# Gated cross-attention and feed-forward layer with low-rank experts, batched in groups

A Trainium2 kernel in raw Bass, and a series of changes to it. Each change is traced through the code, then its result is given.

The 64 batches form 32 groups of two, and each of the five engine programs walks the same `group` sequence: groups 0 to 2 as separate calls, then further groups with two to a trip of a `Fori`, then a tail. One tensor, vector, scalar or gpsimd `group(g, ...)` call mixes the attention of group g, the feed-forward part of group g - 1 and the preparation of group g + 1, selected by `attn`, `ffn` and `nxt`. The sync program loads `X`, `CT` and `MR` two groups ahead into halves chosen by parity and stores the halves of `Y`. Matmul results sit in PSUM banks such as `i_bank[0]` and `i_bank[1]`, which the scalar engine reads for a high part and the vector engine reads for a low part. All ordering between engines comes from semaphores that count upward, and inside `group` the thresholds are computed from the group number or from `half`.

## The inputs

The reference program's inputs, by name, type and shape:

~~~text
x: float32 [64, 128, 256]
ctx_1024: float32 [64, 128, 256]
mask_Bx1x1xS2_bk0: bool [64, 1, 1, 128]
g_xattn: float32 [1]
g_ffn: float32 [1]
L0_xattn_Wq: float32 [256, 256]
L0_xattn_Wk: float32 [256, 256]
L0_xattn_Wv: float32 [256, 256]
L0_xattn_Wo: float32 [256, 256]
L0_xattn_rel_bias: float32 [16, 32]
L0_ffn_wi_w: float32 [1024, 256]
L0_ffn_wo_w: float32 [256, 1024]
L0_ffn_lora_As: float32 [8, 16, 256]
L0_ffn_lora_Bs: float32 [8, 1024, 16]
L0_ffn_top_k_indices: int32 [2]
L0_ffn_top_k_values: float32 [2]
~~~

## The kernel

This version passes the check below. Parts that the changes do not touch are left out, as marked.

~~~python
from contextlib import ExitStack
import concourse.bass as bass
import numpy as np
from concourse import mybir
F32 = mybir.dt.float32
F32R = mybir.dt.float32r
BF16 = mybir.dt.bfloat16
U8 = mybir.dt.uint8
I32 = mybir.dt.int32
ALU = mybir.AluOpType
ACT = mybir.ActivationFunctionType
AX_X = mybir.AxisListType.X
P = 128
NBATCH, SEQ, D = 64, 128, 256
H, DK = 16, 16
DFF, RANK, TOPK = 1024, 16, 2
NBUCKET = 32
GB = 2
GT = GB * SEQ
NG = NBATCH // GB
DC = D // P
FCH = DFF // P
FB = FCH // 2
NBANK = 4
BIG = 1e30
EPS = 1e-5
LOOPS = (NG - 4) // 2
def bucket_one_hot():
    rel = np.arange(-(SEQ - 1), SEQ)
    half = NBUCKET // 2
    exact = half // 2
    dist = np.abs(rel)
    far = exact + (
        np.log(np.maximum(dist, 1).astype(np.float32) / np.float32(exact))
        / np.float32(np.log(SEQ / exact))
        * np.float32(half - exact)
    ).astype(np.int32)
    bucket = (rel > 0) * half + np.where(dist < exact, dist, np.minimum(far, half - 1))
    table = np.zeros((NBUCKET, 2 * SEQ), np.float32)
    table[bucket, np.arange(rel.size)] = 1.0
    return table
def flamingo_layer(nc, x, ctx_t, mask, g_attn, g_ffn, wq_t, wk_t, wv_t, wo_t, rel_bias_t, wi_t, wf_t,
                   lora_a_t, lora_b_t, top_idx, top_val, one_hot, parity_cols, flip_col,
                   bias_scratch, mask_scratch, out):
    x_v = x.rearrange("(g b) t d -> g t b d", b=GB)
    out_v = out.rearrange("(g b) t d -> g t b d", b=GB)
    ctx_v = ctx_t.rearrange("(c p) (g t) -> g p c t", p=P, t=GT)
    mask_v = mask_scratch.rearrange("(g b) k -> g (b k)", b=GB)
    with ExitStack() as stack:
        def sb(name, shape, dt=F32):
            return stack.enter_context(nc.sbuf_tensor(name, shape, dt))
        def bank(name):
            return stack.enter_context(nc.psum_tensor(name, [P, 512], F32))
        def sem(name):
            return stack.enter_context(nc.semaphore(name))
        ident = sb("ident", [P, P])
        ones_row = sb("ones_row", [P, P], BF16)
        gates = sb("gates", [P, 4])
        tanh_g = sb("tanh_g", [P, 2])
        neg_half = sb("neg_half", [P, GB])
# ... lines 61 to 77 left out
        X = sb("X", [P, 2, GB, D])
        X1 = sb("X1", [P, 2, GB, D])
        Y = sb("Y", [P, 2, GB, D])
        XN = sb("XN", [P, GB, D])
        XT = (sb("XT_hi", [P, DC, GT], F32R), sb("XT_lo", [P, DC, GT], F32R))
        CT = sb("CT", [P, 2, DC, GT])
        CTX = (sb("CTX_hi", [P, DC, GT], F32R), sb("CTX_lo", [P, DC, GT], F32R))
        Q = (sb("Q_hi", [P, DC, GT], F32R), sb("Q_lo", [P, DC, GT], F32R))
        K = (sb("K_hi", [P, DC, GB, 2, SEQ], F32R), sb("K_lo", [P, DC, GB, 2, SEQ], F32R))
        V = sb("V", [P, GB, H, 2 * DK])
        MR = sb("MR", [P, 2, GB, SEQ], BF16)
        T = sb("T", [P, GB, H, SEQ])
        PT = sb("PT", [P, NBANK, 512])
        low = sb("low", [P, GB, H])
        low_part = sb("low_part", [P, GB, H])
        row_sum = sb("row_sum", [P, GB, H])
        recip = sb("recip", [P, GB, H])
        recip_wide = sb("recip_wide", [P, GB, H, DK])
        R = sb("R", [P, DC, SEQ])
        O = sb("O", [P, DC, GT])
        OS = (sb("O_hi", [P, DC, GT], F32R), sb("O_lo", [P, DC, GT], F32R))
        stats = sb("stats", [P, GB, 6])
        gate_cell = sb("gate_cell", [P, 1])
        mv = sb("mv", [P, GB, 2])
        var_eps = sb("var_eps", [P, GB])
        rstd = sb("rstd", [P, GB])
        U = sb("U", [P, GT], F32R)
        u_tmp = sb("u_tmp", [P, GT], F32R)
        r1 = sb("r1", [P, 2, 512])
        t2 = sb("t2", [P, 2, 512])
        hf = sb("hf", [P, 2, 512])
        HS = (sb("H_hi", [P, FCH, GT], F32R), sb("H_lo", [P, FCH, GT], F32R))
        s_bank = [bank("s0"), bank("s1")]
        p_bank = [bank("p0"), bank("p1")]
        o_bank = bank("o")
# ... lines 113 to 127 left out
        bias_ready = sem("bias_ready")
        mask_conv = sem("mask_conv")
        mask_stored = sem("mask_stored")
        tanh_ready = sem("tanh_ready")
# ... lines 132 to 134 left out
        ctx_loaded = [sem("ctx_loaded0"), sem("ctx_loaded1")]
        mask_loaded = [sem("mask_loaded0"), sem("mask_loaded1")]
        out_stored = [sem("out_stored0"), sem("out_stored1")]
        s_done = sem("s_done")
        t_done = sem("t_done")
# ... lines 140 to 188 left out
        PARTS = ((1, 0), (0, 1), (0, 0))
# ... lines 190 to 196 left out
        def _(sp):
# ... lines 198 to 211 left out
            for e in range(TOPK):
                which = sp.value_load(idx_sb[0:1, e:e + 1], min_val=0, max_val=lora_a_t.shape[0] - 1)
                sp.dma_start(la_raw[:, :, e, :],
                             lora_a_t[bass.ds(which, 1), :, :].rearrange("e (c p) r -> p (e c) r", p=P)
                             ).then_inc(setup_lora, 16)
                for r in range(4):
                    row = 2 * RANK * r + RANK * e
                    sp.dma_start(ls_raw[row:row + RANK, :],
                                 lora_b_t[bass.ds(which, 1), :, :].rearrange("e r f -> (e r) f")
                                 ).then_inc(setup_lora, 16)
                    if e == 0:
                        sp.dma_start(l0_raw[row:row + RANK, :],
                                     lora_b_t[bass.ds(which, 1), :, :].rearrange("e r f -> (e r) f")
                                     ).then_inc(setup_lora, 16)
            sp.wait_ge(mask_conv, 1)
            sp.dma_start(mask_scratch, mask_bf[:, :]).then_inc(mask_stored, 16)
            sp.wait_ge(mask_stored, 16)
            def load_mask(g, par):
                for j in range(4):
                    sp.dma_start(MR[32 * j:32 * j + 1, par, :, :].rearrange("p b k -> p (b k)").bitcast(F32),
                                 mask_v[bass.ds(g, 1), :].bitcast(F32)).then_inc(mask_loaded[par], 16)
            load_mask(0, 0)
            load_mask(1, 1)
            def group(g, par, half, load, store):
                if not isinstance(g, int):
                    g = sp.snap(g)
                if load:
                    sp.wait_ge(ctx_hi, g + 1)
                    sp.wait_ge(ctx_lo, g + 1)
                    sp.dma_start(CT[:, par, :, :], ctx_v[g + 2] if isinstance(g, int)
                                 else ctx_v[bass.ds(g + 2, 1)].rearrange("g p c t -> p (g c) t")
                                 ).then_inc(ctx_loaded[par], 16)
                    sp.wait_ge(s_done, 8 * g + 8)
                    load_mask(g + 2, par)
                    sp.wait_ge(x1_done, g + 1)
                    sp.dma_start(X[:, par, :, :], x_v[g + 2] if isinstance(g, int)
                                 else x_v[bass.ds(g + 2, 1)].rearrange("g t b d -> t (g b) d")
                                 ).then_inc(x_loaded[par], 16)
                if store:
                    sp.wait_ge(y_evac, g)
                    sp.dma_start(out_v[g - 1] if isinstance(g, int)
                                 else out_v[bass.ds(g - 1, 1)].rearrange("g t b d -> t (g b) d"),
                                 Y[:, 1 - par, :, :]).then_inc(out_stored[1 - par], 16)
            group(0, 0, 0, True, False)
            group(1, 1, 0, True, True)
            group(2, 0, 1, True, True)
            with sp.Fori(0, LOOPS - 1) as i:
                group(2 * i + 3, 1, i + 1, True, True)
                group(2 * i + 4, 0, i + 2, True, True)
            group(NG - 3, 1, None, True, True)
            group(NG - 2, 0, None, False, True)
            group(NG - 1, 1, None, False, True)
            group(NG, 0, None, False, True)
            sp.wait_ge(out_stored[0], 16 * (NG // 2))
            sp.wait_ge(out_stored[1], 16 * (NG // 2))
        @block.gpsimd
        def _(pool):
            nc.gpsimd.memset(l0_raw, 0.0).then_inc(zeroed, 2)
            nc.gpsimd.memset(ls_raw, 0.0).then_inc(zeroed, 2)
            nc.gpsimd.memset(ident[:, :], 1.0).then_inc(pool_setup, 1)
            nc.gpsimd.memset(ones_row[:, :], 1.0).then_inc(pool_setup, 1)
# ... lines 273 to 278 left out
            def inverse_deviation(n):
                pool.wait_ge(mv_done, n)
                nc.gpsimd.tensor_tensor(var_eps[:, :], mv[:, :, 1], eps_col[:, :], ALU.add).then_inc(eps_done, 1)
                pool.wait_ge(eps_done, n)
                nc.gpsimd.tensor_tensor(rstd[:, :], var_eps[:, :], neg_half[:, :], ALU.pow
                                        ).then_inc(rstd_done, 1)
            def context_low(g, par):
                pool.wait_ge(ctx_hi, g + 1)
                nc.gpsimd.tensor_tensor(CTX[1][:, :, :], CT[:, par, :, :], CTX[0][:, :, :].bitcast(F32),
                                        ALU.subtract).then_inc(ctx_lo, 1)
            def hidden_low(g, n):
                k = 4 * g + n
                pool.wait_ge(h_hi, k + 1)
                nc.gpsimd.tensor_tensor(HS[1][:, 2 * n:2 * n + 2, :], hf[:, n % 2, :].rearrange(
                    "p (f t) -> p f t", f=2), HS[0][:, 2 * n:2 * n + 2, :].bitcast(F32), ALU.subtract
                ).then_inc(h_lo, 1)
            def group(g, par, half, attn, ffn, nxt):
                if ffn:
                    for n in range(2):
                        hidden_low(g - 1, n)
                if nxt:
                    inverse_deviation(2 * g + 2)
                    context_low(g + 1, 1 - par)
                if ffn:
                    for n in range(2, 4):
                        hidden_low(g - 1, n)
                if attn:
                    pool.wait_ge(o_hi, g + 1)
                    nc.gpsimd.tensor_tensor(OS[1][:, :, :], O[:, :, :], OS[0][:, :, :].bitcast(F32),
                                            ALU.subtract).then_inc(o_lo, 1)
                    inverse_deviation(2 * g + 3 if nxt else 2 * g + 2)
            inverse_deviation(1)
            context_low(0, 0)
            group(0, 0, 0, True, False, True)
            group(1, 1, 0, True, True, True)
            group(2, 0, 1, True, True, True)
            with pool.Fori(0, LOOPS) as i:
                group(2 * i + 3, 1, i + 1, True, True, True)
                group(2 * i + 4, 0, i + 2, True, True, True)
            group(NG - 1, 1, (NG - 1) // 2, True, True, False)
            group(NG, 0, NG // 2, False, True, False)
        @block.scalar
        def _(act):
            for dst, src in ((gates[:, 0:1], g_attn), (gates[:, 1:2], g_ffn), (gates[:, 2:3], top_val[0:1]),
                             (gates[:, 3:4], top_val[1:2])):
                act.dma_start(dst, src.rearrange("(a b) -> a b", a=1).broadcast_to([P, 1])).then_inc(tanh_ready, 16)
            act.dma_start(parity[:, :], parity_cols).then_inc(tanh_ready, 16)
            act.dma_start(flip[:, :], flip_col).then_inc(tanh_ready, 16)
            act.dma_start(wi_raw, wi_t.rearrange("(c p) f -> p c f", p=P)).then_inc(setup_wi, 16)
            act.dma_start(wf_raw, wf_t.rearrange("(f p) d -> p f d", p=P)).then_inc(setup_wf, 16)
            def context_high(g, par, half):
                act.wait_ge(ctx_loaded[par], 16 * (half + 1))
                if not (isinstance(g, int) and g == 0):
                    act.wait_ge(v_done, g)
                act.activation(CTX[0][:, :, :], CT[:, par, :, :], ACT.Copy).then_inc(ctx_hi, 1)
            def projections(g):
                act.wait_ge(xt_done, g + 1)
                act.activation(XT[0][:, :, :], i_bank[0][:, :].rearrange("p (c t) -> p c t", c=DC),
                               ACT.Copy).then_inc(xt_hi, 1)
                act.wait_ge(q_done, g + 1)
                act.activation(Q[0][:, :, :], i_bank[1][:, :].rearrange("p (c t) -> p c t", c=DC),
                               ACT.Copy).then_inc(q_hi, 1)
            def keys_high(g):
                act.wait_ge(k_done, g + 1)
                for odd in range(2):
                    act.activation(K[0][:, :, :, odd, :].rearrange("p c b k -> p (c b) k"),
                                   i_bank[0][:, :].rearrange("p (a k) -> p a k", k=SEQ),
                                   ACT.Copy, scale=parity[:, odd:odd + 1]).then_inc(k_hi, 1)
            def exps(g, b, first, last):
                for h in range(first, last):
                    act.activation(T[:, b, h, :], T[:, b, h, :], ACT.Exp, bias=low[:, b, h:h + 1], scale=-1.0,
                                   accum_out=row_sum[:, b, h:h + 1]).then_inc(exp_done, 1)
            def wait_low(g, b):
                act.wait_ge(low_done, 2 * g + b + 1)
            def relu_first(g, n):
                k = 4 * g + n
                act.wait_ge(f1_done, k + 1)
                if not (isinstance(g, int) and k < 2):
                    act.wait_ge(h_done, k - 1 if n >= 2 else 4 * g)
                act.activation(r1[:, n % 2, :], i_bank[n % 2][:, :], ACT.Relu).then_inc(relu1, 1)
            def hidden_high(g, n):
                k = 4 * g + n
                act.wait_ge(h_done, k + 1)
                act.activation(HS[0][:, 2 * n:2 * n + 2, :], hf[:, n % 2, :].rearrange("p (f t) -> p f t", f=2),
                               ACT.Copy).then_inc(h_hi, 1)
            def probs(g, b, n):
                k = 8 * g + 4 * b + n
                act.wait_ge(pt_done, k + 1)
                if not (isinstance(g, int) and k < 4):
                    act.wait_ge(av_done, k - 3)
                act.activation(PT[:, n, :], p_bank[n % 2][:, :], ACT.Copy).then_inc(pt_evac, 1)
            def spread(g, b):
                act.wait_ge(r_done, 2 * g + b + 1)
                act.activation(R[:, :, :], o_bank[:, 256:512].rearrange("p (c t) -> p c t", c=DC),
                               ACT.Copy).then_inc(r_evac, 1)
            def group(g, par, half, attn, ffn, nxt):
                if ffn:
                    act.wait_ge(u_done, g)
                    act.activation(U[0:64, :], y_bank[0:64, 0:GT], ACT.Copy).then_inc(u_hi, 1)
                    act.activation(u_tmp[64:128, :], y_bank[64:128, 0:GT], ACT.Copy).then_inc(u_hi, 1)
                if attn:
                    wait_low(g, 0)
                    exps(g, 0, 0, 4)
                if ffn:
                    relu_first(g - 1, 0)
                if attn:
                    exps(g, 0, 4, 8)
                if ffn:
                    relu_first(g - 1, 1)
                    hidden_high(g - 1, 0)
                if attn:
                    exps(g, 0, 8, 14)
                if ffn:
                    relu_first(g - 1, 2)
                    hidden_high(g - 1, 1)
                if attn:
                    exps(g, 0, 14, 16)
                if nxt:
                    context_high(g + 1, 1 - par, half + par)
                if ffn:
                    relu_first(g - 1, 3)
                    hidden_high(g - 1, 2)
                if attn:
                    wait_low(g, 1)
                    for n in range(4):
                        probs(g, 0, n)
                        exps(g, 1, 2 * n, 2 * n + 2)
                if ffn:
                    hidden_high(g - 1, 3)
                if attn:
                    spread(g, 0)
                if nxt:
                    projections(g + 1)
                if attn:
                    exps(g, 1, 8, 16)
                    for n in range(4):
                        probs(g, 1, n)
                    spread(g, 1)
                if nxt:
                    keys_high(g + 1)
                if attn:
                    act.wait_ge(o_norm, 2 * g + 2)
                    act.activation(OS[0][:, :, :], O[:, :, :], ACT.Copy).then_inc(o_hi, 1)
                    act.wait_ge(xt2_done, g + 1)
                    act.activation(XT[0][:, :, :], i_bank[1][:, :].rearrange("p (c t) -> p c t", c=DC),
                                   ACT.Copy).then_inc(xt2_hi, 1)
# ... lines 425 to 441 left out
            act.dma_start(bias_scratch, bias_row[:, :].unsqueeze(1).broadcast_to([H, SEQ, 2 * SEQ])
                          ).then_inc(bias_stored, 16)
            act.wait_ge(bias_stored, 16)
            for c in range(DC):
                for odd in range(2):
                    src = bass.AP(bias_scratch.tensor, (8 * c + odd) * SEQ * 2 * SEQ + SEQ - 1,
                                  [[2 * SEQ - 1, SEQ], [2 * SEQ * 2 * SEQ, 4], [1, SEQ]])
                    act.dma_start(neg_bias[:, 8 * c + 4 * odd:8 * c + 4 * odd + 4, :], src
                                  ).then_inc(bias_ready, 16)
            projections(0)
            keys_high(0)
            group(0, 0, 0, True, False, True)
            group(1, 1, 0, True, True, True)
            group(2, 0, 1, True, True, True)
            with act.Fori(0, LOOPS) as i:
                group(2 * i + 3, 1, i + 1, True, True, True)
                group(2 * i + 4, 0, i + 2, True, True, True)
            group(NG - 1, 1, (NG - 1) // 2, True, True, False)
            group(NG, 0, NG // 2, False, True, False)
        @block.vector
        def _(dve):
            def split_low(dst, raw):
                nc.vector.tensor_tensor(dst[1][:, :, :], raw, dst[0][:, :, :].bitcast(F32), ALU.subtract
                                        ).then_inc(split_lo, 1)
            def scores(g, b):
                for j in range(NBANK + 1):
                    if j < NBANK:
                        k = 8 * g + 4 * b + j
                        dve.wait_ge(s_done, k + 1)
                        if j == 0 and not (isinstance(g, int) and g == 0):
                            dve.wait_ge(pt_done, 8 * g + 4 * b - 4)
                        nc.vector.tensor_tensor(
                            T[:, b, j::4, :], neg_bias[:, j::4, :],
                            s_bank[j % 2][:, :].rearrange("p (h k) -> p h k", h=4), ALU.subtract
                        ).then_inc(t_done, 1)
                    if j >= 1:
                        k = 8 * g + 4 * b + j - 1
                        dve.wait_ge(t_done, k + 1)
                        last = nc.vector.tensor_reduce(low[:, b, j - 1::4], T[:, b, j - 1::4, :], AX_X, ALU.min)
                last.then_inc(low_done, 1)
            def reciprocal(g, b):
                dve.wait_ge(exp_done, 32 * g + 16 * b + 16)
                for c in range(DC):
                    last = nc.vector.reciprocal(
                        recip[:, b, 8 * c:8 * c + 8].rearrange("p (j odd) -> p odd j", odd=2),
                        row_sum[:, b, 8 * c:8 * c + 8].rearrange("p (odd j) -> p odd j", odd=2))
                last.then_inc(recip_small, 1)
                dve.wait_ge(recip_small, 2 * g + b + 1)
                nc.vector.tensor_copy(recip_wide[:, b, :, :],
                                      recip[:, b, :].unsqueeze(2).broadcast_to([P, H, DK])
                                      ).then_inc(recip_done, 1)
            def normalise(g, b):
                dve.wait_ge(r_evac, 2 * g + b + 1)
                dve.wait_ge(av_done, 8 * g + 4 * b + 4)
                if b == 0 and not (isinstance(g, int) and g == 0):
                    dve.wait_ge(o_hi, g)
                    dve.wait_ge(o_lo, g)
                nc.vector.tensor_tensor(
                    O[:, :, b * SEQ:(b + 1) * SEQ], R[:, :, :],
                    o_bank[:, 0:256].rearrange("p (c t) -> p c t", c=DC), ALU.mult).then_inc(o_norm, 1)
            def layernorm_stats(src, n):
                for b in range(GB):
                    nc.vector.bn_stats(stats[:, b, :], src[:, b, :]).then_inc(stat_done, 1)
                dve.wait_ge(stat_done, GB * n)
                nc.vector.memset(gate_cell[:, :], 0.0)
                for b in range(GB):
                    last = nc.vector.bn_aggr(mv[:, b, :], stats[:, b, :])
                last.then_inc(mv_done, 1)
            def layernorm_apply(src, n, done):
                dve.wait_ge(rstd_done, n)
                for b in range(GB):
                    nc.vector.tensor_scalar(XN[:, b, :], src[:, b, :], mv[:, b, 0:1], rstd[:, b:b + 1],
                                            ALU.subtract, ALU.mult).then_inc(done, 1)
            def first_layernorm(g, par, half, n):
                dve.wait_ge(x_loaded[par], 16 * (half + 1))
                layernorm_stats(X[:, par, :, :], n)
            def low_part_of(dst, psum, hi_sem, hi_count, done):
                dve.wait_ge(hi_sem, hi_count)
                nc.vector.scalar_tensor_tensor(
                    out=dst[1][:, :, :].rearrange("p c t -> p (c t)"),
                    in0=dst[0][:, :, :].rearrange("p c t -> p (c t)").bitcast(F32), scalar=-1.0,
                    in1=psum[:, :], op0=ALU.mult, op1=ALU.add).then_inc(done, 1)
            def projections(g):
                low_part_of(XT, i_bank[0], xt_hi, g + 1, xt_lo)
                low_part_of(Q, i_bank[1], q_hi, g + 1, q_lo)
            def keys_values(g):
                dve.wait_ge(k_hi, 2 * g + 2)
                for odd in range(2):
                    nc.vector.scalar_tensor_tensor(
                        out=K[1][:, :, :, odd, :].rearrange("p c b k -> p (c b) k"),
                        in0=i_bank[0][:, :].rearrange("p (a k) -> p a k", k=SEQ),
                        scalar=parity[:, odd:odd + 1],
                        in1=K[0][:, :, :, odd, :].rearrange("p c b k -> p (c b) k").bitcast(F32),
                        op0=ALU.mult, op1=ALU.subtract).then_inc(k_lo, 1)
                dve.wait_ge(v_done, g + 1)
                pairs = V[:, :, :, :].rearrange("p b h e -> p (b h e)").rearrange(
                    "p (a s) -> p a s", s=4 * DK)
                for odd in range(2):
                    at = (2 * DK + DK) * odd
                    last = nc.vector.tensor_copy(
                        pairs[:, :, at:at + DK],
                        i_bank[1][:, :].rearrange("p (a odd e) -> p a odd e", odd=2, e=DK)[:, :, odd, :])
                last.then_inc(v_evac, 1)
            def hidden(g, n):
                k = 4 * g + n
                dve.wait_ge(f1b_done, k + 1)
                nc.vector.tensor_scalar(t2[:, n % 2, :], i_bank[n % 2][:, :], 0.0, gates[:, 3:4],
                                        ALU.max, ALU.mult).then_inc(t2_done, 1)
                dve.wait_ge(t2_done, k + 1)
                if not (isinstance(g, int) and k < 2):
                    dve.wait_ge(h_lo, k - 1 if n >= 2 else 4 * g)
                nc.vector.scalar_tensor_tensor(out=hf[:, n % 2, :], in0=r1[:, n % 2, :], scalar=gates[:, 2:3],
                                               in1=t2[:, n % 2, :], op0=ALU.mult, op1=ALU.add
                                               ).then_inc(h_done, 1)
            def group(g, par, half, attn, ffn, nxt):
                n = 2 * g + 2 if nxt else 2 * g + 1
                if attn:
                    scores(g, 0)
                if ffn:
                    dve.wait_ge(u_hi, 2 * g)
                    nc.vector.scalar_tensor_tensor(out=U[64:128, :], in0=u_tmp[64:128, :].bitcast(F32),
                                                   scalar=-1.0, in1=y_bank[64:128, 0:GT],
                                                   op0=ALU.mult, op1=ALU.add).then_inc(u_lo, 1)
                    hidden(g - 1, 0)
                if attn:
                    scores(g, 1)
                if ffn:
                    hidden(g - 1, 1)
                if nxt:
                    first_layernorm(g + 1, 1 - par, half + par, n)
                if ffn:
                    hidden(g - 1, 2)
                if attn:
                    reciprocal(g, 0)
                if nxt:
                    if not (isinstance(g, int) and g == 0):
                        dve.wait_ge(xt2_done, g)
                    layernorm_apply(X[:, 1 - par, :, :], n, ln1_done)
                if ffn:
                    hidden(g - 1, 3)
                if attn:
                    normalise(g, 0)
                if nxt:
                    projections(g + 1)
                if attn:
                    reciprocal(g, 1)
                    normalise(g, 1)
                if nxt:
                    keys_values(g + 1)
                if attn:
                    dve.wait_ge(wo_done, g + 1)
                    nc.vector.scalar_tensor_tensor(
                        out=X1[:, par, :, :].rearrange("p b d -> p (b d)"), in0=i_bank[0][:, :],
                        scalar=tanh_g[:, 0:1], in1=X[:, par, :, :].rearrange("p b d -> p (b d)"),
                        op0=ALU.mult, op1=ALU.add).then_inc(x1_done, 1)
                    dve.wait_ge(x1_done, g + 1)
                    layernorm_stats(X1[:, par, :, :], n + 1)
                    if nxt:
                        dve.wait_ge(xt_done, g + 2)
                    layernorm_apply(X1[:, par, :, :], n + 1, ln2_done)
                if ffn:
                    dve.wait_ge(y_done, g)
                    if not isinstance(g, int) or g >= 3:
                        dve.wait_ge(out_stored[1 - par], 16 * (half - 1 + par))
                    nc.vector.scalar_tensor_tensor(
                        out=Y[:, 1 - par, :, :].rearrange("p b d -> p (b d)"), in0=y_bank[:, :],
                        scalar=tanh_g[:, 1:2], in1=X1[:, 1 - par, :, :].rearrange("p b d -> p (b d)"),
                        op0=ALU.mult, op1=ALU.add).then_inc(y_evac, 1)
                if attn:
                    low_part_of(XT, i_bank[1], xt2_hi, g + 1, xt2_lo)
            dve.wait_ge(setup_small, 48)
            nc.vector.tensor_scalar(mask_bf[:, :], mask_u8[:, :], BIG, -BIG, ALU.mult, ALU.add
                                    ).then_inc(mask_conv, 1)
            first_layernorm(0, 0, 0, 1)
            layernorm_apply(X[:, 0, :, :], 1, ln1_done)
            for m, n in enumerate("qk"):
# ... lines 618 to 621 left out
            for r in range(4):
                last = nc.vector.tensor_copy(la[0][:, :, r, :], la_raw[:, :, :, :].rearrange("p c e r -> p c (e r)"))
            last.then_inc(split_lo, 1)
            dve.wait_ge(split_lo, 3)
            for r in range(4):
                last = nc.vector.tensor_tensor(la[1][:, :, r, :], la_raw[:, :, :, :].rearrange("p c e r -> p c (e r)"),
                                               la[0][:, :, r, :].bitcast(F32), ALU.subtract)
            last.then_inc(split_lo, 1)
            nc.vector.tensor_scalar(ls_flip, ls_raw, flip[:, 0:1], None, ALU.mult).then_inc(split_lo, 1)
            nc.vector.tensor_copy(lora0[:, :], l0_raw).then_inc(split_lo, 1)
            dve.wait_ge(split_lo, 6)
            nc.vector.tensor_copy(lora_step[:, :], ls_flip).then_inc(split_lo, 1)
            dve.wait_ge(split_lo, 7)
            for rows in (slice(32, 64), slice(96, 128)):
                nc.vector.tensor_tensor(lora0[rows, :], l0_raw[rows, :], lora0[rows, :].bitcast(F32),
                                        ALU.subtract).then_inc(split_lo, 1)
                nc.vector.tensor_tensor(lora_step[rows, :], ls_flip[rows, :], lora_step[rows, :].bitcast(F32),
                                        ALU.subtract).then_inc(split_lo, 1)
            for m, n in enumerate("vo"):
                dve.wait_ge(split_hi, m + 3)
                split_low(w_attn[n], w_raw[n])
            dve.wait_ge(split_hi, 5)
            split_low(wi, wi_raw)
            dve.wait_ge(split_hi, 6)
            split_low(wf, wf_raw)
            projections(0)
            keys_values(0)
            dve.wait_ge(bias_ready, 64)
            dve.wait_ge(split_lo, 15)
            group(0, 0, 0, True, False, True)
            group(1, 1, 0, True, True, True)
            group(2, 0, 1, True, True, True)
            with dve.Fori(0, LOOPS) as i:
                group(2 * i + 3, 1, i + 1, True, True, True)
                group(2 * i + 4, 0, i + 2, True, True, True)
            group(NG - 1, 1, (NG - 1) // 2, True, True, False)
            group(NG, 0, NG // 2, False, True, False)
        @block.tensor
        def _(pe):
            def scores(g, b, par, half):
                if b == 0:
                    pe.wait_ge(q_lo, g + 1)
                    pe.wait_ge(k_lo, 2 * g + 2)
                    pe.wait_ge(mask_loaded[par], 64 * (half + 1))
                for j in range(NBANK):
                    k = 8 * g + 4 * b + j
                    if not (isinstance(g, int) and k < 2):
                        pe.wait_ge(t_done, k - 1)
                    rows = slice(32 * j, 32 * j + 32)
                    s = s_bank[j % 2]
                    nc.tensor.matmul(s[:, :].rearrange("p (h k) -> p h k", h=4), ones_row[32 * j:32 * j + 1, :],
                                     MR[32 * j:32 * j + 1, par, b:b + 1, :].broadcast_to([1, 4, SEQ]), start=True, stop=False)
                    for c in range(DC):
                        for a, w in PARTS:
# ... lines 676 to 680 left out
            def attend(g, b, n):
                k = 8 * g + 4 * b + n
                pe.wait_ge(pt_evac, k + 1)
                if n == 0:
                    pe.wait_ge(v_evac, g + 1)
                    if not (isinstance(g, int) and k < 4):
                        pe.wait_ge(o_norm, 2 * g + b)
                c, odd = n // 2, n % 2
                for j in range(4):
                    last = nc.tensor.matmul(
                        o_bank[32 * j:32 * j + 32, c * SEQ:(c + 1) * SEQ], V[:, b, 8 * c + 2 * j + odd, :],
                        PT[:, n, j * SEQ:(j + 1) * SEQ], start=(odd == 0), stop=(odd == 1))
                last.then_inc(av_done, 1)
            def attention(g, b):
                for n in range(NBANK):
                    k = 8 * g + 4 * b + n
                    pe.wait_ge(exp_done, 32 * g + 16 * b + 4 * n + 4)
                    if not (isinstance(g, int) and k < 2):
                        pe.wait_ge(pt_evac, k - 1)
                    for m in range(4):
# ... lines 701 to 713 left out
            def transposed_norm(bank_, done, ready, count):
                pe.wait_ge(ready, count)
                for c in range(DC):
                    for b in range(GB):
                        last = nc.tensor.transpose(bank_[:, c * GT + b * SEQ:c * GT + (b + 1) * SEQ],
                                                   XN[:, b, c * P:(c + 1) * P], ident[:, :])
                last.then_inc(done, 1)
            def by_channel(bank_, w, act_, done):
                for m in range(DC):
                    for c in range(DC):
                        for a, s in PARTS:
                            last = nc.tensor.matmul(bank_[:, m * GT:(m + 1) * GT], w[s][:, c, m * P:(m + 1) * P],
                                                    act_[a][:, c, :], start=(c == 0 and (a, s) == PARTS[0]),
                                                    stop=(c == DC - 1 and (a, s) == (0, 0)))
                last.then_inc(done, 1)
            def by_token(bank_, act_, w, chunks, done):
                for b in range(GB):
                    for c in range(chunks):
                        for a, s in PARTS:
                            last = nc.tensor.matmul(bank_[:, b * D:(b + 1) * D], act_[a][:, c, b * SEQ:(b + 1) * SEQ],
                                                    w[s][:, c, :], start=(c == 0 and (a, s) == PARTS[0]),
                                                    stop=(c == chunks - 1 and (a, s) == (0, 0)))
                last.then_inc(done, 1)
# ... lines 737 to 754 left out
            def hidden_second(g, n):
                pe.wait_ge(relu1, 4 * g + n + 1)
                for m in range(2):
                    f = 2 * n + m
                    last = nc.tensor.matmul(i_bank[n % 2][:, m * GT:(m + 1) * GT], lora_step[:, f * P:(f + 1) * P],
                                            U[:, :], start=False, stop=(m == 1), skip_group_check=True)
                last.then_inc(f1b_done, 1)
            def next_group(g, first):
                transposed_norm(i_bank[0], xt_done, ln1_done, 2 * g + 2)
                pe.wait_ge(xt_lo, g + 1)
                by_channel(i_bank[1], w_attn["q"], XT, q_done)
            def next_keys_values(g):
                pe.wait_ge(ctx_lo, g + 1)
                pe.wait_ge(xt_lo, g + 1)
                by_channel(i_bank[0], w_attn["k"], CTX, k_done)
                pe.wait_ge(q_lo, g + 1)
                by_token(i_bank[1], CTX, w_attn["v"], DC, v_done)
            def group(g, par, half, attn, ffn, nxt):
                if attn:
                    scores(g, 0, par, half)
                if ffn:
                    pe.wait_ge(xt2_lo, g)
                    if not isinstance(g, int) or g > 1:
                        pe.wait_ge(y_evac, g - 1)
                    for c in range(DC):
                        for a, s in PARTS:
                            last = nc.tensor.matmul(
                                y_bank[:, 0:GT], la[s][:, c, :, :].rearrange("p r e -> p (r e)"),
                                XT[a][:, c, :], start=(c == 0 and (a, s) == PARTS[0]),
                                stop=(c == DC - 1 and (a, s) == (0, 0)))
                    last.then_inc(u_done, 1)
                    hidden_first(g - 1, 0)
                    hidden_first(g - 1, 1)
                    hidden_second(g - 1, 0)
                    hidden_first(g - 1, 2)
                if attn:
                    scores(g, 1, par, half)
                if ffn:
                    hidden_second(g - 1, 1)
                    hidden_first(g - 1, 3)
                    hidden_second(g - 1, 2)
                    hidden_second(g - 1, 3)
                if attn:
                    attention(g, 0)
                if nxt:
                    if ffn:
                        pe.wait_ge(t2_done, 4 * g)
                    else:
                        pe.wait_ge(k_lo, 2 * g + 2)
                        pe.wait_ge(v_evac, g + 1)
                    next_group(g + 1, False)
                if attn:
                    attention(g, 1)
                if nxt:
                    next_keys_values(g + 1)
                if attn:
                    pe.wait_ge(o_lo, g + 1)
                    if nxt:
                        pe.wait_ge(k_lo, 2 * g + 4)
                    else:
                        pe.wait_ge(t2_done, 4 * g)
                    by_token(i_bank[0], OS, w_attn["o"], DC, wo_done)
                if ffn:
                    pe.wait_ge(h_lo, 4 * g)
                    by_token(y_bank, HS, wf, FCH, y_done)
                if attn:
                    if nxt:
                        pe.wait_ge(v_evac, g + 2)
                    transposed_norm(i_bank[1], xt2_done, ln2_done, 2 * g + 2)
            pe.wait_ge(ident_ready, 1)
            pe.wait_ge(setup_small, 48)
            nc.tensor.matmul(y_bank[0:H, 0:2 * SEQ], rel_sb[:, :], one_hot_sb[:, :], start=True, stop=True
                             ).then_inc(bias_psum, 1)
            transposed_norm(i_bank[0], xt_done, ln1_done, 2)
            pe.wait_ge(split_lo, 15)
            pe.wait_ge(xt_lo, 1)
            by_channel(i_bank[1], w_attn["q"], XT, q_done)
            next_keys_values(0)
            pe.wait_ge(bias_row_ready, 1)
            group(0, 0, 0, True, False, True)
            group(1, 1, 0, True, True, True)
            group(2, 0, 1, True, True, True)
            with pe.Fori(0, LOOPS) as i:
                group(2 * i + 3, 1, i + 1, True, True, True)
                group(2 * i + 4, 0, i + 2, True, True, True)
            group(NG - 1, 1, (NG - 1) // 2, True, True, False)
            group(NG, 0, NG // 2, False, True, False)
_OUT = "out"
def kernel(**inputs):
    import concourse.bacc as bacc
    from concourse.bass_utils import run_bass_kernel_spmd as run
    nc = bacc.Bacc("TRN2", target_bir_lowering=False, num_devices=1)
    def laid(name, a):
        a = np.ascontiguousarray(a)
        arrays[name] = a
        return nc.dram_tensor(name, a.shape, mybir.dt.from_np(a.dtype), kind="ExternalInput").ap()
    arrays = {}
# ... lines 852 to 874 left out
    args.append(nc.dram_tensor("bias_scratch", (H, SEQ, 2 * SEQ), F32, kind="Internal").ap())
    args.append(nc.dram_tensor("mask_scratch", (NBATCH, SEQ), BF16, kind="Internal").ap())
    args.append(nc.dram_tensor(_OUT, (NBATCH, SEQ, D), F32, kind="ExternalOutput").ap())
# ... lines 878 to 881 left out
~~~

## The check

Each version is built for the chip and then run in the instruction-level simulator with its race detector on. The run must end, and the outputs must be finite and agree with the reference within bounds. A version can fail by a data race (a PSUM bank conflict among them), a semaphore race, a deadlock, NaN or inf, wrong values, a read of memory that it has not written, or a refusal by the build. The simulator fills memory that was never written with NaN and refuses most reads of bytes that still belong to an earlier tile.

## Change 1, to the kernel above

~~~diff
--- before.py
+++ after.py
@@ -24,7 +24,7 @@
 NBANK = 4
 BIG = 1e30
 EPS = 1e-5
-LOOPS = (NG - 4) // 2
+LOOPS = (NG - 2) // 2
 def bucket_one_hot():
     rel = np.arange(-(SEQ - 1), SEQ)
     half = NBUCKET // 2
@@ -45,7 +45,7 @@
     x_v = x.rearrange("(g b) t d -> g t b d", b=GB)
     out_v = out.rearrange("(g b) t d -> g t b d", b=GB)
     ctx_v = ctx_t.rearrange("(c p) (g t) -> g p c t", p=P, t=GT)
-    mask_v = mask_scratch.rearrange("(g b) k -> g (b k)", b=GB)
+    mask_v = mask_scratch.rearrange("(g b) k -> g b k", b=GB)
     with ExitStack() as stack:
         def sb(name, shape, dt=F32):
             return stack.enter_context(nc.sbuf_tensor(name, shape, dt))
@@ -97,7 +97,6 @@
         O = sb("O", [P, DC, GT])
         OS = (sb("O_hi", [P, DC, GT], F32R), sb("O_lo", [P, DC, GT], F32R))
         stats = sb("stats", [P, GB, 6])
-        gate_cell = sb("gate_cell", [P, 1])
         mv = sb("mv", [P, GB, 2])
         var_eps = sb("var_eps", [P, GB])
         rstd = sb("rstd", [P, GB])
@@ -228,8 +227,8 @@
             sp.wait_ge(mask_stored, 16)
             def load_mask(g, par):
                 for j in range(4):
-                    sp.dma_start(MR[32 * j:32 * j + 1, par, :, :].rearrange("p b k -> p (b k)").bitcast(F32),
-                                 mask_v[bass.ds(g, 1), :].bitcast(F32)).then_inc(mask_loaded[par], 16)
+                    sp.dma_start(MR[32 * j:32 * j + 1, par, :, :], mask_v[g:g + 1] if isinstance(g, int)
+                                 else mask_v[bass.ds(g, 1)]).then_inc(mask_loaded[par], 16)
             load_mask(0, 0)
             load_mask(1, 1)
             def group(g, par, half, load, store):
@@ -253,11 +252,9 @@
                                  else out_v[bass.ds(g - 1, 1)].rearrange("g t b d -> t (g b) d"),
                                  Y[:, 1 - par, :, :]).then_inc(out_stored[1 - par], 16)
             group(0, 0, 0, True, False)
-            group(1, 1, 0, True, True)
-            group(2, 0, 1, True, True)
             with sp.Fori(0, LOOPS - 1) as i:
-                group(2 * i + 3, 1, i + 1, True, True)
-                group(2 * i + 4, 0, i + 2, True, True)
+                group(2 * i + 1, 1, i, True, True)
+                group(2 * i + 2, 0, i + 1, True, True)
             group(NG - 3, 1, None, True, True)
             group(NG - 2, 0, None, False, True)
             group(NG - 1, 1, None, False, True)
@@ -310,11 +307,9 @@
             inverse_deviation(1)
             context_low(0, 0)
             group(0, 0, 0, True, False, True)
-            group(1, 1, 0, True, True, True)
-            group(2, 0, 1, True, True, True)
             with pool.Fori(0, LOOPS) as i:
-                group(2 * i + 3, 1, i + 1, True, True, True)
-                group(2 * i + 4, 0, i + 2, True, True, True)
+                group(2 * i + 1, 1, i, True, True, True)
+                group(2 * i + 2, 0, i + 1, True, True, True)
             group(NG - 1, 1, (NG - 1) // 2, True, True, False)
             group(NG, 0, NG // 2, False, True, False)
         @block.scalar
@@ -451,11 +446,9 @@
             projections(0)
             keys_high(0)
             group(0, 0, 0, True, False, True)
-            group(1, 1, 0, True, True, True)
-            group(2, 0, 1, True, True, True)
             with act.Fori(0, LOOPS) as i:
-                group(2 * i + 3, 1, i + 1, True, True, True)
-                group(2 * i + 4, 0, i + 2, True, True, True)
+                group(2 * i + 1, 1, i, True, True, True)
+                group(2 * i + 2, 0, i + 1, True, True, True)
             group(NG - 1, 1, (NG - 1) // 2, True, True, False)
             group(NG, 0, NG // 2, False, True, False)
         @block.vector
@@ -503,7 +496,7 @@
                 for b in range(GB):
                     nc.vector.bn_stats(stats[:, b, :], src[:, b, :]).then_inc(stat_done, 1)
                 dve.wait_ge(stat_done, GB * n)
-                nc.vector.memset(gate_cell[:, :], 0.0)
+                dve.wait_ge(mask_conv, 1)
                 for b in range(GB):
                     last = nc.vector.bn_aggr(mv[:, b, :], stats[:, b, :])
                 last.then_inc(mv_done, 1)
@@ -525,8 +518,8 @@
                 low_part_of(XT, i_bank[0], xt_hi, g + 1, xt_lo)
                 low_part_of(Q, i_bank[1], q_hi, g + 1, q_lo)
             def keys_values(g):
-                dve.wait_ge(k_hi, 2 * g + 2)
                 for odd in range(2):
+                    dve.wait_ge(k_hi, 2 * g + odd + 1)
                     nc.vector.scalar_tensor_tensor(
                         out=K[1][:, :, :, odd, :].rearrange("p c b k -> p (c b) k"),
                         in0=i_bank[0][:, :].rearrange("p (a k) -> p a k", k=SEQ),
@@ -601,8 +594,7 @@
                     layernorm_apply(X1[:, par, :, :], n + 1, ln2_done)
                 if ffn:
                     dve.wait_ge(y_done, g)
-                    if not isinstance(g, int) or g >= 3:
-                        dve.wait_ge(out_stored[1 - par], 16 * (half - 1 + par))
+                    dve.wait_ge(out_stored[1 - par], 16 * (half - 1 + par))
                     nc.vector.scalar_tensor_tensor(
                         out=Y[:, 1 - par, :, :].rearrange("p b d -> p (b d)"), in0=y_bank[:, :],
                         scalar=tanh_g[:, 1:2], in1=X1[:, 1 - par, :, :].rearrange("p b d -> p (b d)"),
@@ -649,11 +641,9 @@
             dve.wait_ge(bias_ready, 64)
             dve.wait_ge(split_lo, 15)
             group(0, 0, 0, True, False, True)
-            group(1, 1, 0, True, True, True)
-            group(2, 0, 1, True, True, True)
             with dve.Fori(0, LOOPS) as i:
-                group(2 * i + 3, 1, i + 1, True, True, True)
-                group(2 * i + 4, 0, i + 2, True, True, True)
+                group(2 * i + 1, 1, i, True, True, True)
+                group(2 * i + 2, 0, i + 1, True, True, True)
             group(NG - 1, 1, (NG - 1) // 2, True, True, False)
             group(NG, 0, NG // 2, False, True, False)
         @block.tensor
@@ -832,11 +822,9 @@
             next_keys_values(0)
             pe.wait_ge(bias_row_ready, 1)
             group(0, 0, 0, True, False, True)
-            group(1, 1, 0, True, True, True)
-            group(2, 0, 1, True, True, True)
             with pe.Fori(0, LOOPS) as i:
-                group(2 * i + 3, 1, i + 1, True, True, True)
-                group(2 * i + 4, 0, i + 2, True, True, True)
+                group(2 * i + 1, 1, i, True, True, True)
+                group(2 * i + 2, 0, i + 1, True, True, True)
             group(NG - 1, 1, (NG - 1) // 2, True, True, False)
             group(NG, 0, NG // 2, False, True, False)
 _OUT = "out"
~~~

The change moves groups 1 and 2 into every engine's `Fori` with `LOOPS = (NG - 2) // 2`, reshapes the mask DMA, replaces the `gate_cell` memset with a `mask_conv` wait, drops a guard, and splits the `k_hi` wait. Two things are to be checked: whether `keys_values` and `keys_high` never access `i_bank[0]` simultaneously, and whether the first looped pass's waits still protect every reused buffer.

`keys_high` waits for `k_done` and issues two activations, `odd` 0 and `odd` 1. Both read all of `i_bank[0]`, and each adds 1 to `k_hi` on completion. `keys_values` now waits for `2 * g + odd + 1` before each of its own reads of that bank. In the prologue call `keys_values(0)` the `odd` 0 instruction is released at `k_hi` 1. At that count only the first activation has finished; the second is next on the scalar queue and reads the same bank on all 128 partitions. No line orders it before the vector read. The Trainium skill, page "PSUM — Partial Sum Buffer", states that a ScalarE read and a VectorE read of one bank and quadrant collide when they happen at once.

The first looped pass runs groups 1 and 2. Its `out_stored` thresholds are 16 * (0 - 1 + 1) and 16 * (1 - 1 + 0), both 0, and neither half of `Y` has been written before. In group 1, `relu_first` and `hidden` wait for 0, 0, 1 and 2 over `n`. Those waits hold, but the two reads of `i_bank[0]` can overlap already in the prologue.

Verdict: it fails with a data race.

Result: the version failed with a data race.

~~~text
PsumBankConflict: PSUM bank conflict (core 0): DVE READ(i0) and the earlier Activation READ(i0) both use PSUM bank 5, partitions 0-31, and nothing orders them: the earlier instruction is Activation instruction #26 and engine DVE is only synchronized with Activation instructions through #25. Two engines may not access one 2048-byte PSUM bank within the same 32-partition quadrant at the same time, reads included and whether or not their bytes overlap (here partitions 0-127 on Activation and 0-127 on DVE): the bank is one single-ported RAM per partition and the hardware does not arbitrate. On trn2 the NEFF runs to completion and NRT reports TRAINIUM_NC_ERROR_TYPE_PSUM_COLLISION (NRT_EXEC_COMPLETED_WITH_ERR, code 1004), a colliding read can return corrupted data and a colliding Activation or DVE write is mostly dropped; measured for every pairing of a PE write, an Activation read or write and a DVE read or write in one block, clean across quadrants and across banks. Order the two with a semaphore wait, or put them on different banks. (neuron-cc's scheduler fences such pairs, in a pass concourse does not run; Tile serializes the accesses to each PSUM bank.)
[cut]
~~~

## Change 2, to the kernel above

~~~diff
--- before.py
+++ after.py
@@ -24,7 +24,7 @@
 NBANK = 4
 BIG = 1e30
 EPS = 1e-5
-LOOPS = (NG - 4) // 2
+LOOPS = (NG - 2) // 2
 def bucket_one_hot():
     rel = np.arange(-(SEQ - 1), SEQ)
     half = NBUCKET // 2
@@ -253,11 +253,9 @@
                                  else out_v[bass.ds(g - 1, 1)].rearrange("g t b d -> t (g b) d"),
                                  Y[:, 1 - par, :, :]).then_inc(out_stored[1 - par], 16)
             group(0, 0, 0, True, False)
-            group(1, 1, 0, True, True)
-            group(2, 0, 1, True, True)
             with sp.Fori(0, LOOPS - 1) as i:
-                group(2 * i + 3, 1, i + 1, True, True)
-                group(2 * i + 4, 0, i + 2, True, True)
+                group(2 * i + 1, 1, i, True, True)
+                group(2 * i + 2, 0, i + 1, True, True)
             group(NG - 3, 1, None, True, True)
             group(NG - 2, 0, None, False, True)
             group(NG - 1, 1, None, False, True)
@@ -310,11 +308,9 @@
             inverse_deviation(1)
             context_low(0, 0)
             group(0, 0, 0, True, False, True)
-            group(1, 1, 0, True, True, True)
-            group(2, 0, 1, True, True, True)
             with pool.Fori(0, LOOPS) as i:
-                group(2 * i + 3, 1, i + 1, True, True, True)
-                group(2 * i + 4, 0, i + 2, True, True, True)
+                group(2 * i + 1, 1, i, True, True, True)
+                group(2 * i + 2, 0, i + 1, True, True, True)
             group(NG - 1, 1, (NG - 1) // 2, True, True, False)
             group(NG, 0, NG // 2, False, True, False)
         @block.scalar
@@ -451,11 +447,9 @@
             projections(0)
             keys_high(0)
             group(0, 0, 0, True, False, True)
-            group(1, 1, 0, True, True, True)
-            group(2, 0, 1, True, True, True)
             with act.Fori(0, LOOPS) as i:
-                group(2 * i + 3, 1, i + 1, True, True, True)
-                group(2 * i + 4, 0, i + 2, True, True, True)
+                group(2 * i + 1, 1, i, True, True, True)
+                group(2 * i + 2, 0, i + 1, True, True, True)
             group(NG - 1, 1, (NG - 1) // 2, True, True, False)
             group(NG, 0, NG // 2, False, True, False)
         @block.vector
@@ -601,8 +595,7 @@
                     layernorm_apply(X1[:, par, :, :], n + 1, ln2_done)
                 if ffn:
                     dve.wait_ge(y_done, g)
-                    if not isinstance(g, int) or g >= 3:
-                        dve.wait_ge(out_stored[1 - par], 16 * (half - 1 + par))
+                    dve.wait_ge(out_stored[1 - par], 16 * (half - 1 + par))
                     nc.vector.scalar_tensor_tensor(
                         out=Y[:, 1 - par, :, :].rearrange("p b d -> p (b d)"), in0=y_bank[:, :],
                         scalar=tanh_g[:, 1:2], in1=X1[:, 1 - par, :, :].rearrange("p b d -> p (b d)"),
@@ -649,11 +642,9 @@
             dve.wait_ge(bias_ready, 64)
             dve.wait_ge(split_lo, 15)
             group(0, 0, 0, True, False, True)
-            group(1, 1, 0, True, True, True)
-            group(2, 0, 1, True, True, True)
             with dve.Fori(0, LOOPS) as i:
-                group(2 * i + 3, 1, i + 1, True, True, True)
-                group(2 * i + 4, 0, i + 2, True, True, True)
+                group(2 * i + 1, 1, i, True, True, True)
+                group(2 * i + 2, 0, i + 1, True, True, True)
             group(NG - 1, 1, (NG - 1) // 2, True, True, False)
             group(NG, 0, NG // 2, False, True, False)
         @block.tensor
~~~

The change sets `LOOPS` to `(NG - 2) // 2`, starts the sync, gpsimd, scalar and vector loops at group 1, and makes the `out_stored` wait before the `Y` write unconditional. Two things are to be checked: whether all five engines, `block.tensor` included, run the same sequence of groups, and whether the `out_stored` threshold protects each half of `Y` from the first looped pass onward.

`NG` is 32, so `LOOPS` is 15. The gpsimd, scalar and vector programs run group 0, groups 1 to 30 in the loop, then 31 and 32; sync loops 14 times over 1 to 28 and then runs 29 to 32. `block.tensor` keeps its calls for groups 1 and 2 and its `2 * i + 3`, so its trip `i` = 14 runs groups 31 and 32 with `nxt` set.

In that group 31, `next_group(g + 1, False)` waits for `ln1_done` at 2 * 32 + 2 = 66. The vector program adds 2 for each of groups 0 to 31, which is 64, because its own group 31 has `nxt` False. PE stops there, before `attention(g, 1)` and the `wo_done` matmuls. Vector waits in `normalise(31, 1)` for `r_evac` 64, so its next `Y` write never comes: `y_evac` stays at 30 and sync waits for 31.

The `out_stored` threshold is 16 * i in groups 2 * i + 1 and 2 * i + 2, and i stores have left that half. `Y` is protected, while PE waits forever.

Verdict: it deadlocks.

Result: the version deadlocked.

~~~text
DeadlockException: Deadlock detected!
simulate(): machine quiescent with 20 timeline(s) still parked — deadlock:
  core 0 I-1461: parked on SemWait { wait: SyncWait { sync_type: semaphore, id: 137, ant_name: Some("r_evac"), wait_mode: sem_ge_imm, wait_value: Some(64), wait_reg: None }, receive_overhead_ns: 11 }
  core 0 I-231: parked on SemWait { wait: SyncWait { sync_type: semaphore, id: 176, ant_name: Some("y_evac"), wait_mode: sem_ge_imm, wait_value: Some(31), wait_reg: None }, receive_overhead_ns: 0 }
  core 0 I-2766: parked on DeviceAcquire { device: Engine { engine: PE, component: WAIT_STAGE }, role: OTHER, parts: DeviceParts { mask: 65535, mode: 0 } }
[cut]
~~~

## Change 3, to the kernel above

~~~diff
--- before.py
+++ after.py
@@ -601,8 +601,7 @@
                     layernorm_apply(X1[:, par, :, :], n + 1, ln2_done)
                 if ffn:
                     dve.wait_ge(y_done, g)
-                    if not isinstance(g, int) or g >= 3:
-                        dve.wait_ge(out_stored[1 - par], 16 * (half - 1 + par))
+                    dve.wait_ge(out_stored[1 - par], 16 * (half - 1 + par))
                     nc.vector.scalar_tensor_tensor(
                         out=Y[:, 1 - par, :, :].rearrange("p b d -> p (b d)"), in0=y_bank[:, :],
                         scalar=tanh_g[:, 1:2], in1=X1[:, 1 - par, :, :].rearrange("p b d -> p (b d)"),
~~~

The change removes the condition on the vector engine's `out_stored` wait, so that every group with `ffn` set waits before it writes `Y`. Two things are to be checked: whether the threshold `16 * (half - 1 + par)` is one that stores already issued can reach in groups 1 and 2, and whether in later groups it covers the last store from the same half of `Y`.

Group 1 is called as `group(1, 1, 0, True, True, True)`, so its threshold is 16 * (0 - 1 + 1) = 0. Group 2 is called as `group(2, 0, 1, True, True, True)`, giving 16 * (1 - 1 + 0) = 0. A count that starts at zero meets both, and group 0 has `ffn` False. Group 1 writes `Y[:, 0]` and group 2 writes `Y[:, 1]`, each for the first time, so no store needs to have finished.

In the loop, group 2 * i + 3 waits on `out_stored[0]` for 16 * (i + 1). The stores from half 0 before it carry results 0, 2, up to 2 * i, which is i + 1 stores of 16 each. Group 2 * i + 4 waits on `out_stored[1]` for 16 * (i + 1), matching results 1 to 2 * i + 1. Groups 31 and 32 wait for 240, against 15 stores from each half. Sync issues the next store from a half only after `y_evac` counts the new write, so one store per semaphore is in flight and the full count covers the last one.

Verdict: it passes the check.

Result: the version passed the check.

## Change 4, on top of change 3

~~~diff
--- before.py
+++ after.py
@@ -310,11 +310,9 @@
             inverse_deviation(1)
             context_low(0, 0)
             group(0, 0, 0, True, False, True)
-            group(1, 1, 0, True, True, True)
-            group(2, 0, 1, True, True, True)
             with pool.Fori(0, LOOPS) as i:
-                group(2 * i + 3, 1, i + 1, True, True, True)
-                group(2 * i + 4, 0, i + 2, True, True, True)
+                group(2 * i + 1, 1, i, True, True, True)
+                group(2 * i + 2, 0, i + 1, True, True, True)
             group(NG - 1, 1, (NG - 1) // 2, True, True, False)
             group(NG, 0, NG // 2, False, True, False)
         @block.scalar
@@ -451,11 +449,9 @@
             projections(0)
             keys_high(0)
             group(0, 0, 0, True, False, True)
-            group(1, 1, 0, True, True, True)
-            group(2, 0, 1, True, True, True)
             with act.Fori(0, LOOPS) as i:
-                group(2 * i + 3, 1, i + 1, True, True, True)
-                group(2 * i + 4, 0, i + 2, True, True, True)
+                group(2 * i + 1, 1, i, True, True, True)
+                group(2 * i + 2, 0, i + 1, True, True, True)
             group(NG - 1, 1, (NG - 1) // 2, True, True, False)
             group(NG, 0, NG // 2, False, True, False)
         @block.vector
@@ -831,11 +827,9 @@
             next_keys_values(0)
             pe.wait_ge(bias_row_ready, 1)
             group(0, 0, 0, True, False, True)
-            group(1, 1, 0, True, True, True)
-            group(2, 0, 1, True, True, True)
             with pe.Fori(0, LOOPS) as i:
-                group(2 * i + 3, 1, i + 1, True, True, True)
-                group(2 * i + 4, 0, i + 2, True, True, True)
+                group(2 * i + 1, 1, i, True, True, True)
+                group(2 * i + 2, 0, i + 1, True, True, True)
             group(NG - 1, 1, (NG - 1) // 2, True, True, False)
             group(NG, 0, NG // 2, False, True, False)
 _OUT = "out"
~~~

The change removes the separate calls for groups 1 and 2 from the gpsimd, scalar and tensor programs and starts their loops at group 1, with `LOOPS` as printed. Two things are to be checked: whether these three engines run every group that the sync and vector programs run, and whether `relu_first`'s `h_done` wait holds for group 1 when `g` is a loop expression.

`LOOPS` is 14 here. The gpsimd, scalar and tensor loops now cover groups 1 to 28, and the next calls are `NG - 1` = 31 and 32. Sync and vector still run every group from 0 to 32, so three programs leave out groups 29 and 30.

After group 28, PE enters `scores(31, 0)` and waits for `q_lo` at 32. Vector has added 1 in each of `projections(0)` to `projections(29)`, so the count is 30. Vector is in `scores(29, 0)`, waiting for `s_done` at 8 * 29 + 1 = 233; PE's groups 0 to 28 account for 232 and it never runs group 29. Each waits for the other. Scalar waits in group 31 for `u_done` 31, but PE raised it once in each of groups 1 to 28, and its next raise lies behind `scores(31, 0)`.

For group 1, `relu_first(g - 1, n)` has thresholds 0 and 0 for `n` 0 and 1, then `k - 1` = 1 and 2. Each guards the matching half of `r1`, so that wait holds; the missing groups stop the engines.

Verdict: it deadlocks.

Result: the version deadlocked.

~~~text
DeadlockException: Deadlock detected!
simulate(): machine quiescent with 26 timeline(s) still parked — deadlock:
  core 0 I-1305: parked on SemWait { wait: SyncWait { sync_type: semaphore, id: 127, ant_name: Some("s_done"), wait_mode: sem_ge_reg, wait_value: None, wait_reg: Some("DVE_tmp_1301") }, receive_overhead_ns: 11 }
  core 0 I-246: parked on SemWait { wait: SyncWait { sync_type: semaphore, id: 127, ant_name: Some("s_done"), wait_mode: sem_ge_imm, wait_value: Some(240), wait_reg: None }, receive_overhead_ns: 0 }
  core 0 I-2903: parked on SemWait { wait: SyncWait { sync_type: semaphore, id: 157, ant_name: Some("q_lo"), wait_mode: sem_ge_imm, wait_value: Some(32), wait_reg: None }, receive_overhead_ns: 12 }
[cut]
~~~
